# A change to a kernel

A Trainium2 kernel in raw Bass. Each change is traced through the code before it is run; then its result is given, and at the end why.

## The inputs

From the reference program:

~~~python
kernel_name = 'mk_seq_preln_d1_jaxref_r4_7e21e1'
~~~

The reference program's inputs, by name, type and shape:

~~~text
L0_attn_x: float32 [8, 512, 256]
L0_attn_Wq: float32 [256, 256]
L0_attn_Wk: float32 [256, 256]
L0_attn_Wv: float32 [256, 256]
L0_attn_Wo: float32 [256, 256]
L0_attn_norm_w: float32 [256]
L0_ffn_gate_w: float32 [256, 8]
L0_ffn_dense_1_w: float32 [8, 1024, 256]
L0_ffn_dense_1_b: float32 [8, 1024]
L0_ffn_dense_2_w: float32 [8, 256, 512]
L0_ffn_dense_2_b: float32 [8, 256]
~~~

## The kernel

This version passes the check below. Parts that the changes do not touch are left out, as marked.

~~~python
import math
from contextlib import ExitStack
import concourse.bass as bass
from concourse import mybir
ALU = mybir.AluOpType
ACT = mybir.ActivationFunctionType
AX = mybir.AxisListType.X
F32 = mybir.dt.float32
F16 = mybir.dt.float16
I32 = mybir.dt.int32
P = 128
NSEQ, L, D = 8, 512, 256
T = NSEQ * L
C = L // P
KD = D // P
NH = KD
HALF = P // 2
E, FF = 8, 512
FJ = FF // P
RT = 256
SR = RT // P
REGION = T + RT
SPARE = E * REGION
NT = 2 * T // RT + E - 1
ROW = 2 * D + 8
WORDS = ROW // 2
SX = 2.0 ** 11
SW = 2.0 ** 8
SH = 2.0 ** 8
ALPHA, LIMIT = 1.702, 9.0
SILU_MAX = ALPHA * LIMIT / (1 + math.exp(-ALPHA * LIMIT))
EPS_LN, EPS_RMS = 1e-5, 1e-6
WCH = 1024
W1COLS, W2COLS = E * KD * 2 * FF, E * FJ * D
NCH = (W1COLS + W2COLS) // WCH
CPS = NCH // NSEQ
SETUP, ROUTE_A, ROUTE_B, PLAN, WSTEPS = 12, 13, 10, 18, 4
CF = {}
_at = 0
for _name, _n in (("ident", P), ("mask", P), ("base", E), ("tie", E), ("eidx", E), ("tile", NT), ("tile_row", NT),
                  ("half", C), ("ones", E), ("low", 1), ("tok", T // P)):
    CF[_name] = (_at, _at + _n)
    _at += _n
CFN = _at
class Seq:
    def __init__(self, j, c, unroll=2):
        self.j, self.c = j, c
        self.n = unroll * j + c
        self.par = c % 2
        self.half = unroll // 2 * j + c // 2
    def upto(self, per, count=None):
        return self.n * per + (per if count is None else count)
    def upto_half(self, per):
        return self.half * per + per
class Tile(Seq):
    def __init__(self, j, c):
        super().__init__(j, c, 4)
        self.slot = c % 4
        self.turn = j + c // 4
def build_kernel(nc, x, wqkv, wo, norm_w, gate_w, we, b1, b2, cf, ch, pad, out):
    rows_dram = nc.dram_tensor("dispatched_rows", (SPARE + REGION, WORDS), I32).ap()
    with ExitStack() as ctx:
        def sb(name, shape, dt=F32):
            return ctx.enter_context(nc.sbuf_tensor(name, shape, dt))
        def sem(name):
            return ctx.enter_context(nc.semaphore(name))
# ... lines 67 to 77 left out
        xs = sb("xs", [P, 2, C, D])
        xr = sb("xr", [P, C, D])
        xhl = sb("xhl", [P, 2, C, D], F16)
        xT = sb("xT", [P, 2, KD, L], F16)
        ff = sb("ff", [P, NH * L])
        kk = sb("kk", [P, NH, L])
# ... lines 84 to 91 left out
        ots = sb("ots", [P, NH, L])
        xn2 = sb("xn2", [P, C, D])
        x2T = sb("x2T", [P, KD, L])
        rows = sb("rows", [P, 2, C, ROW], F16)
        st = sb("st", [P, C, 6])
        st2 = sb("st2", [P, C, 6])
# ... lines 98 to 113 left out
        dest = sb("dest", [P, 2, 2, C], I32)
# ... lines 115 to 123 left out
        ps = ctx.enter_context(nc.psum_tensor("ps", [P, 8, 512], F32))
        def bank(i):
            return ps[:, i, :]
        def bank16(i):
            return ps[:, i, :].bitcast(F16)
        def const(name):
            a, b = CF[name]
            return cfs[:, a:b]
        identh, upper, ones16 = chs[:, 0:P], chs[:, P:2 * P], chs[:, 2 * P:3 * P]
        ident = const("ident")
        names = """x_in0 x_in1 xr_in x2_out small_in wq_in wo_in const_in st_in0 st_in1 pads_in pad_out zero_out
            setup split_high split_low we_scaled we_high we_low
            ln1_stats ln1_mv ln1_var rstd1 xn_ready xh_ready xl_ready t1_done xT_ready kp_done qp_done vp_done
            sig_k dec_ready sig_q v_ready scan_prep scan_done mid_done rmid_done e_done q_done qt_ready re_done kt_ready
            a_done at_ready kt_done kts_ready kv_done sm_ready ot_done ots_ready sq_ready ss_done ssv_ready rms_ready
            y_done x2_ready ln2_stats ln2_mv ln2_var rstd2 xn2_ready rowhi_ready rowlo_ready x2t_done x2T_ready lg_done
            route_a wsig_ready rk_done route_b tok_ready disp0 disp1 plan_done
            xg_in0 xg_in1 xg_in2 xg_in3 tx_done xtc_ready g1_done sv_ready h_ready g2_done y_ready meta_ready w_ready added held""".split()
        S = {n: sem(n) for n in names}
        x_in, disp, st_in = ([S[f"{n}{i}"] for i in range(2)] for n in ("x_in", "disp", "st_in"))
        xg_in = [S[f"xg_in{i}"] for i in range(4)]
        rows32 = rows[:].bitcast(F32)
        rows_i = rows[:].bitcast(I32)
        wq_stage = qt[:].rearrange("p a h l -> p (a h l)")[:, 0:3 * KD * D]
        def flat(t):
            names = " ".join("abcde"[:len(t.shape) - 1])
            return t[:].rearrange(f"p {names} -> p ({names})") if len(t.shape) > 2 else t[:]
        def row_buffer(t, i):
            return t[:, i.slot // 2, i.slot % 2 * SR:(i.slot % 2 + 1) * SR]
        def xTm(i):
            return flat(xT)[:, i.par * 4 * RT:(i.par + 1) * 4 * RT].rearrange("p (q t) -> p q t", t=RT)
        def silu_of(i):
            return flat((kk, qq)[i.par]).rearrange("p (q t) -> p q t", t=RT)
        def value_of(i):
            return flat((ff, at)[i.par]).rearrange("p (q t) -> p q t", t=RT)
        def hhl(i):
            return flat((ots, xn2)[i.par]).bitcast(F16).rearrange("p (a q t) -> p a q t", a=2, t=RT)
        def y_of(i):
            return flat(x2T)[:, i.par * SR * D:(i.par + 1) * SR * D].rearrange("p (s d) -> p s d", d=D)
        block = ctx.enter_context(nc.Block())
        x_v = x.rearrange("(s p) d -> p s d", p=P)
        out_v = out.rearrange("(s p) d -> p s d", p=P)
        def wait(eng, name, value):
            if isinstance(value, int) and value <= 0:
                return
            eng.wait_ge(S[name] if isinstance(name, str) else name, value)
        def wait_apart(eng, *waits):
            for name, v in waits:
                wait(eng, name, v)
                if not isinstance(v, int):
                    eng.sem_inc(S["held"], 1)
        def pipelined(eng, first, last, one, unroll=2):
            assert (last - first + 1) % unroll == 0
            with eng.Fori(0, (last - first + 1) // unroll) as j:
                for u in range(unroll):
                    one(j, first + u)
        def stages(c):
            return [0 <= q < NSEQ for q in (c + 2, c + 1, c, c - 1)]
        def iterations(eng, one):
            for c in (-2, -1, 0):
                one(0, c)
            pipelined(eng, 1, 4, one)
            for c in range(5, NSEQ + 1):
                one(0, c)
        @block.sync
        def _(sp):
            sp.dma_start(cfs[:], cf).then_inc(S["const_in"], 16)
            sp.dma_start(xs[:, 0], x_v[:, 0:C]).then_inc(x_in[0], 16)
            sp.dma_start(chs[:], ch).then_inc(S["const_in"], 16)
            sp.dma_start(qt[:].rearrange("p a h l -> p (a h l)")[:, 0:3 * KD * D], wqkv).then_inc(S["wq_in"], 16)
            sp.dma_start(xs[:, 1], x_v[:, C:2 * C]).then_inc(x_in[1], 16)
            sp.dma_start(wos[:], wo).then_inc(S["wo_in"], 16)
            sp.dma_start(nws[:], norm_w).then_inc(S["wo_in"], 16)
            sp.dma_start(gws[:], gate_w).then_inc(S["small_in"], 16)
            sp.dma_start(b1s[:], b1).then_inc(S["small_in"], 16)
            for p in range(2):
                sp.dma_start(vv[p:p + 1].rearrange("p a c d -> p (a c d)"), b2).then_inc(S["small_in"], 16)
            sp.dma_start(pads[:], pad).then_inc(S["pads_in"], 16)
            sp.dma_start(xr[:], x_v[:, 0:C]).then_inc(S["xr_in"], 16)
            sp.wait_ge(S["pads_in"], 16)
            sp.dma_start(rows_dram[SPARE:SPARE + RT, :].rearrange("(s p) n -> p s n", p=P), pads[:]).then_inc(S["pad_out"], 16)
            sp.wait_ge(S["setup"], 1)
            sp.dma_start(out_v[:, T // P:T // P + SR, :], resets[:, 0:SR * D].rearrange("p (s d) -> p s d", d=D)).then_inc(S["zero_out"], 16)
            def weights_in(m, slot):
                wait_apart(sp, ("we_low", m - 1))
                sp.dma_start(wst[:, slot], we[:, bass.ds(m * WCH, WCH)]).then_inc(st_in[slot], 16)
            weights_in(0, 0)
            weights_in(1, 1)
            def one(j, c):
                b = Seq(j, c)
                if 0 <= c:
                    for q in range(CPS if c < NSEQ - 1 else CPS - 2):
                        weights_in(b.n * CPS + 2 + q, (CPS * c + q) % 2)
                    wait_apart(sp, ("x2_ready", b.upto(C)))
                    sp.dma_start(out_v[:, bass.ds(b.n * C, C)], xr[:]).then_inc(S["x2_out"], 16)
                if c + 3 < NSEQ:
                    a = Seq(j, c + 3)
                    wait_apart(sp, ("xl_ready", b.upto(1, 2)),
                                   ("ss_done", b.upto(1)))
                    sp.dma_start(xs[:, a.par], x_v[:, bass.ds(a.n * C, C)]).then_inc(x_in[a.par], 16)
                if 0 <= c < NSEQ - 1:
                    wait_apart(sp, ("x2_out", b.upto(16)), ("xn2_ready", b.upto(C)))
                    a = Seq(j, c + 1)
                    sp.dma_start(xr[:], x_v[:, bass.ds(a.n * C, C)]).then_inc(S["xr_in"], 16)
            one(0, -1)
            one(0, 0)
            pipelined(sp, 1, 4, one)
            for c in range(5, NSEQ):
                one(0, c)
            sp.wait_ge(S["plan_done"], PLAN)
            for e in range(E):
                row = sp.value_load(plani[0:1, 2, e:e + 1], min_val=0, max_val=SPARE - RT)
                sp.dma_start(rows_dram[bass.ds(row, RT), :].rearrange("(s p) n -> p s n", p=P), pads[:]).then_inc(S["pad_out"], 16)
            sp.wait_ge(S["pad_out"], 16 * (E + 1))
            for i in range(2):
                sp.wait_ge(disp[i], 16 * 2 * C * NSEQ // 2)
            def tile_in(j, c):
                i = Tile(j, c)
                wait_apart(sp, ("tx_done", i.upto(1, -3)),
                               ("meta_ready", i.upto(2, -6)))
                row = sp.value_load(roff[0:1, bass.ds(i.n, 1)], min_val=0, max_val=SPARE)
                sp.dma_start(row_buffer(rows_i, i), rows_dram[bass.ds(row, RT), :].rearrange("(s p) n -> p s n", p=P)).then_inc(xg_in[i.slot], 16)
            for c in range(7):
                tile_in(0, c)
            pipelined(sp, 7, NT - 1, tile_in, 4)
            sp.wait_ge(S["x2_out"], 16 * NSEQ)
            sp.wait_ge(S["zero_out"], 16)
            sp.wait_ge(S["added"], 32 * NT)
        @block.tensor
        def _(pe):
            def chunk(c):
                return slice(c * P, (c + 1) * P)
            def transposed_x(b, part):
                wait(pe, "xT_ready", b.upto(2, 0))
                wait(pe, "x2_ready", b.upto(C, -C))
                wait(pe, ("xh_ready", "xl_ready")[part], b.upto(1))
                for k in range(KD):
                    for c in range(C):
                        mm = pe.transpose(bank16(part)[:, k * L + c * P:k * L + (c + 1) * P],
                                          xhl[:, part, c, k * P:(k + 1) * P], identh)
                mm.then_inc(S["t1_done"], 1)
            def three(o, lhs, rhs):
                terms = [(k, a, c) for k in range(KD) for a, c in ((0, 0), (0, 1), (1, 0))]
                for n, (k, a, c) in enumerate(terms):
                    mm = pe.matmul(o, lhs(a, k), rhs(c, k), start=n == 0, stop=n == len(terms) - 1)
                return mm
            def project_heads(b, which, name):
                for h in range(NH):
                    if which == 1:
                        wait(pe, "v_ready", b.upto(2, h - 1))
                        if h == 0:
                            wait(pe, "xT_ready", b.upto(2))
                    else:
                        wait(pe, "sig_k", b.upto(2 * NH, 2 * h + 2))
                    three(bank(2 + h), lambda a, k: wp[:, a, which, k, h * P:(h + 1) * P],
                          lambda a, k: xT[:, a, k, :]).then_inc(S[name], 1)
            def project_v(b):
                for pair in range(2):
                    wait(pe, "q_done", b.upto(NH, pair + 1))
                    for c in range(2 * pair, 2 * pair + 2):
                        mm = three(bank(2 + pair)[:, c % 2 * D:(c % 2 + 1) * D],
                                   lambda a, k: xT[:, a, k, chunk(c)], lambda a, k: wp[:, a, 2, k, :])
                    mm.then_inc(S["vp_done"], 1)
            def scores(b):
                wait(pe, "kt_ready", b.upto(1))
                wait(pe, "qt_ready", b.upto(1))
                wait(pe, "ssv_ready", b.upto(1, 0))
                wait(pe, "route_b", b.upto(ROUTE_B, 2 - 2 * ROUTE_B))
                for h in range(NH):
                    for c in range(C):
                        mm = pe.matmul(bank(4 + h)[:, chunk(c)], kk[:, h, chunk(c)], qt[:, b.par, h, chunk(c)],
                                       start=True, stop=True)
                    mm.then_inc(S["a_done"], 1)
            def keys(b):
                for h in range(NH):
                    wait(pe, "sq_ready", b.upto(NH, h + 1 - NH))
                    for c in range(C - 1):
                        mm = pe.transpose(bank(6 + h)[:, chunk(c)], kk[:, h, chunk(c)], ident)
                    mm.then_inc(S["kt_done"], 1)
            def states(b):
                wait(pe, "at_ready", b.upto(2 * NH))
                wait(pe, "kts_ready", b.upto(NH))
                wait(pe, "v_ready", b.upto(2))
                for h in range(NH):
                    for c in range(C - 1):
                        mm = pe.matmul(bank(4 + h)[:, chunk(c)], kTs[:, h, c, :], vv[:, b.par, c, h * P:(h + 1) * P],
                                       start=True, stop=True)
                mm.then_inc(S["kv_done"], 1)
            def outputs(b):
                wait(pe, "sm_ready", b.upto(5))
                for h in range(NH):
                    for c in range(C):
                        mm = pe.matmul(bank(6 + h)[:, chunk(c)], vv[:, b.par, c, h * P:(h + 1) * P], at[:, h, c, :],
                                       start=True, stop=c == 0)
                        if c:
                            mm = pe.matmul(bank(6 + h)[:, chunk(c)], sm[:, c - 1, h, :], qt[:, b.par, h, chunk(c)],
                                           start=False, stop=True)
                    mm.then_inc(S["ot_done"], 1)
            def squares(b):
                wait(pe, "sq_ready", b.upto(NH))
                for c in range(C):
                    for h in range(NH):
                        mm = pe.matmul(bank(4)[:, c:c + 1], xs[:, 1 - b.par].rearrange("p c d -> p (c d)")[:, h * L + c * P:h * L + (c + 1) * P],
                                       const("ones")[:, 0:1], start=h == 0, stop=h == NH - 1)
                mm.then_inc(S["ss_done"], 1)
            def mixed(b, last):
                if not last:
                    wait(pe, "xT_ready", b.upto(2, 4))
                wait(pe, "x2T_ready", b.upto(KD, 0))
                for c in range(C):
                    for h in range(NH):
                        mm = pe.matmul(bank(c // 2)[:, c % 2 * D:(c % 2 + 1) * D], ots[:, h, chunk(c)], wos[:, h, :],
                                       start=h == 0, stop=h == NH - 1)
                    if c % 2:
                        mm.then_inc(S["y_done"], 1)
            def transposed_x2(b, last):
                wait(pe, "xn2_ready", b.upto(C))
                if not last:
                    wait(pe, "xT_ready", b.upto(2, 6))
                for k in range(KD):
                    for c in range(C):
                        mm = pe.transpose(bank(k)[:, chunk(c)], xn2[:, c, k * P:(k + 1) * P], ident)
                    mm.then_inc(S["x2t_done"], 1)
            def gates(b, last=False):
                wait(pe, "x2T_ready", b.upto(KD))
                if not last:
                    wait(pe, "sm_ready", b.upto(5, 10))
                for c in range(C):
                    for k in range(KD):
                        mm = pe.matmul(bank(5)[:, c * E:(c + 1) * E], x2T[:, k, chunk(c)], gws[:, k, :],
                                       start=k == 0, stop=k == KD - 1)
                mm.then_inc(S["lg_done"], 1)
            def ranks(b):
                wait(pe, "route_a", b.upto(ROUTE_A))
                for c in range(C):
                    for d in range(c + 1):
                        mm = pe.matmul(bank(5)[:, 64 + c * E:64 + (c + 1) * E], upper if d == c else ones16, msel[:, d, :],
                                       start=d == 0, stop=d == c)
                for d in range(C):
                    mm = pe.matmul(bank(5)[:, 128:128 + E], ones16, msel[:, d, :], start=d == 0, stop=d == C - 1)
                mm.then_inc(S["rk_done"], 1)
            def one(j, c):
                n, p, m, r = stages(c)
                a1, a, b, z = (Seq(j, c + 2 - q) for q in range(4))
                if r:
                    transposed_x2(z, last=not p)
                if p:
                    project_heads(a, 1, "kp_done")
                if r:
                    gates(z, last=not m)
                if m:
                    outputs(b)
                if r:
                    ranks(z)
                if p:
                    project_heads(a, 0, "qp_done")
                if m:
                    squares(b)
                    mixed(b, last=not p)
                if p:
                    project_v(a)
                    scores(a)
                    keys(a)
                if n:
                    transposed_x(a1, 0)
                if p:
                    states(a)
                if n:
                    transposed_x(a1, 1)
            pe.wait_ge(S["const_in"], 32)
            pe.wait_ge(S["small_in"], 64)
            pe.wait_ge(S["split_low"], 1)
            pe.wait_ge(S["setup"], SETUP)
            iterations(pe, one)
            def tile_transposed(i):
                wait(pe, xg_in[i.slot], i.turn * 16 + 16)
                wait(pe, "xtc_ready", i.upto(1, -1))
                for part in range(2):
                    for k in range(KD):
                        for s in range(SR):
                            mm = pe.transpose(bank16(4 + i.par)[:, (2 * part + k) * RT + s * P:(2 * part + k) * RT + (s + 1) * P],
                                              row_buffer(rows, i)[:, s, part * D + k * P:part * D + (k + 1) * P], identh)
                mm.then_inc(S["tx_done"], 1)
            def up(i, e):
                pe.wait_ge(S["xtc_ready"], i.upto(1))
                for j in range(FJ):
                    wait(pe, "sv_ready", i.upto(2 * FJ, 2 * j + 2 - 2 * FJ))
                    for g in range(2):
                        terms = [(k, a, c) for k in range(KD) for a, c in ((0, 0), (0, 1), (1, 0))]
                        for n, (k, a, c) in enumerate(terms):
                            lhs = wes[:, a, bass.ds(e * (KD * 2 * FF) + (k * 2 * FF + g * FF + j * P), P)]
                            mm = pe.matmul(bank(j)[:, g * RT:(g + 1) * RT], lhs, xTm(i)[:, 2 * c + k, :],
                                           start=n == 0, stop=n == len(terms) - 1)
                    mm.then_inc(S["g1_done"], 1)
            def down(i, e):
                pe.wait_ge(S["h_ready"], i.upto(4))
                wait(pe, "y_ready", i.upto(SR, -SR))
                for s in range(SR):
                    o = bank(6 + i.par)[:, s * D:(s + 1) * D]
                    pe.matmul(o, ones2[0:2, :], b2s[0:2, bass.ds(e * D, D)], start=True, stop=False)
                    for j in range(FJ):
                        for a, c in ((0, 0), (1, 0), (0, 1)):
                            rhs = wes[:, c, bass.ds(e * (FJ * D) + (W1COLS + j * D), D)]
                            mm = pe.matmul(o, hhl(i)[:, a, j, s * P:(s + 1) * P], rhs, start=False, stop=j == FJ - 1 and (a, c) == (0, 1))
                mm.then_inc(S["g2_done"], 1)
            def tile(j, c, t=True, u=True, d=True):
                i = Tile(j, c)
                if t:
                    tile_transposed(Tile(j, c + 1))
                if u:
                    up(i, pe.value_load(etab[0:1, bass.ds(i.n, 1)], min_val=0, max_val=E - 1))
                if d:
                    z = Tile(j, c - 1)
                    down(z, pe.value_load(etab[0:1, bass.ds(z.n, 1)], min_val=0, max_val=E - 1))
            tile(0, -1, u=False, d=False)
            tile(0, 0, d=False)
            for c in range(1, 5):
                tile(0, c)
            pipelined(pe, 5, NT - 3, tile, 4)
            tile(0, NT - 2)
            tile(0, NT - 1, t=False)
            tile(0, NT, t=False, u=False)
        @block.scalar
        def _(act):
            act.wait_ge(S["wq_in"], 16)
            act.activation(wq_stage, wq_stage, ACT.Copy, scale=SW).then_inc(S["split_high"], 1)
            act.wait_ge(S["split_high"], 1)
            act.activation(wp[:, 0].rearrange("p q k d -> p (q k d)"), wq_stage, ACT.Copy).then_inc(S["split_high"], 1)
            def split_weights(b, q, slot):
                m = b.n * CPS + q
                act.wait_ge(st_in[slot], (CPS * b.j + (CPS * b.c + q) // 2) * 16 + 16)
                act.activation(wst[:, slot], wst[:, slot], ACT.Copy, scale=SW).then_inc(S["we_scaled"], 1)
                act.wait_ge(S["we_scaled"], m + 1)
                act.activation(wes[:, 0, bass.ds(m * WCH, WCH)], wst[:, slot], ACT.Copy).then_inc(S["we_high"], 1)
            def high(a):
                wait(act, "xn_ready", a.upto(C))
                wait(act, "t1_done", a.upto(2, -1))
                act.activation(xhl[:, 0], xs[:, a.par], ACT.Copy).then_inc(S["xh_ready"], 1)
            def one(j, c):
                n, p, m, r = stages(c)
                a1, a, b, z = (Seq(j, c + 2 - q) for q in range(4))
                slot = lambda q: (CPS * c + q) % 2
                if r:
                    for k in range(KD):
                        act.wait_ge(S["x2t_done"], z.upto(KD, k + 1))
                        wait(act, "lg_done", z.upto(1, 0))
                        act.activation(x2T[:, k], bank(k), ACT.Copy).then_inc(S["x2T_ready"], 1)
                if p:
                    for h in range(NH):
                        act.wait_ge(S["kp_done"], a.upto(NH, h + 1))
                        if h == 0:
                            wait(act, "kt_ready", a.upto(1, 0))
                        act.activation(ff[:, h * L:(h + 1) * L], bank(2 + h), ACT.Sigmoid, scale=1 / (SX * SW)).then_inc(S["sig_k"], 1)
                        wait(act, "kt_done", a.upto(NH, 0))
                        act.activation(kk[:, h], bank(2 + h), ACT.Sigmoid, scale=-1 / (SX * SW)).then_inc(S["sig_k"], 1)
                    act.wait_ge(S["sig_k"], a.upto(2 * NH))
                    act.activation(ff[:], ff[:], ACT.Sigmoid).then_inc(S["dec_ready"], 1)
                if m:
                    split_weights(b, 0, slot(0))
                    sq = xs[:, 1 - b.par].rearrange("p c d -> p (c d)")
                    for h in range(NH):
                        act.wait_ge(S["ot_done"], b.upto(NH, h + 1))
                        wait(act, "y_done", b.upto(2, 0))
                        act.activation(ots[:, h], bank(6 + h), ACT.Copy).then_inc(S["ots_ready"], 1)
                        act.activation(sq[:, h * L:(h + 1) * L], bank(6 + h), ACT.Square).then_inc(S["sq_ready"], 1)
                if r:
                    act.wait_ge(S["route_a"], z.upto(ROUTE_A))
                    for i, sign in enumerate((1, -1)):
                        act.activation(wsig[:, i], rc[:, 6], ACT.Sigmoid, scale=sign / SX).then_inc(S["wsig_ready"], 1)
                if p:
                    for h in range(NH):
                        act.wait_ge(S["qp_done"], a.upto(NH, h + 1))
                        wait(act, "qt_ready", a.upto(1, 0))
                        act.activation(qq[:, h], bank(2 + h), ACT.Sigmoid, scale=1 / (SX * SW)).then_inc(S["sig_q"], 1)
                if m:
                    for q in range(1, CPS):
                        split_weights(b, q, slot(q))
                if p:
                    for pair in range(2):
                        act.wait_ge(S["vp_done"], a.upto(2, pair + 1))
                        act.activation(vv[:, a.par, 2 * pair:2 * pair + 2].rearrange("p c d -> p (c d)"), bank(2 + pair), ACT.Copy,
                                       scale=1 / (SX * SW)).then_inc(S["v_ready"], 1)
                if n:
                    wait(act, "xn_ready", a1.upto(C))
                    wait(act, "t1_done", a1.upto(2, -1))
                    act.activation(xhl[:, 0], xs[:, a1.par], ACT.Copy).then_inc(S["xh_ready"], 1)
                if p:
                    for h in range(NH):
                        wait(act, "kt_done", a.upto(NH, h + 1))
                        act.activation(kTs[:, h], bank(6 + h)[:, 0:(C - 1) * P].rearrange("p (c t) -> p c t", t=P),
                                       ACT.Copy).then_inc(S["kts_ready"], 1)
                if n:
                    for part in range(2):
                        wait(act, "t1_done", a1.upto(2, part + 1))
                        wait(act, "vp_done", a1.upto(2, 0))
                        act.activation(xT[:, part], bank16(part).rearrange("p (k t) -> p k t", t=L), ACT.Copy)\
                            .then_inc(S["xT_ready"], 1)
                if m:
                    act.wait_ge(S["xn2_ready"], b.upto(C))
                    wait(act, disp[b.par], b.half * (2 * C * 16))
                    act.activation(rows[:, b.par, :, 0:D], xn2[:], ACT.Copy).then_inc(S["rowhi_ready"], 1)
            act.wait_ge(S["setup"], SETUP)
            for c in range(-2, 3):
                one(0, c)
            pipelined(act, 3, 4, one)
            for c in range(5, NSEQ + 1):
                one(0, c)
            def tile(j, c, t=True, u=True):
                i = Tile(j, c)
                if t:
                    a = Tile(j, c + 1)
                    act.wait_ge(S["tx_done"], a.upto(1))
                    wait(act, "g1_done", a.upto(FJ, -FJ))
                    act.activation(xTm(a), bank16(4 + a.par).rearrange("p (q t) -> p q t", t=RT), ACT.Copy).then_inc(S["xtc_ready"], 1)
                if u:
                    e = act.value_load(etab[0:1, bass.ds(i.n, 1)], min_val=0, max_val=E - 1)
                    wait(act, "h_ready", i.upto(4, -4))
                    for q in range(FJ):
                        act.wait_ge(S["g1_done"], i.upto(FJ, q + 1))
                        act.activation(silu_of(i)[:, q, :], bank(q)[:, 0:RT], ACT.Silu, bias=b1s[:, bass.ds(e * 2 * FJ + q, 1)],
                                       scale=ALPHA / (SX * SW)).then_inc(S["sv_ready"], 1)
                        act.activation(value_of(i)[:, q, :], bank(q)[:, RT:2 * RT], ACT.Identity,
                                       bias=b1s[:, bass.ds(e * 2 * FJ + (FJ + q), 1)],
                                       scale=SH / (ALPHA * SX * SW)).then_inc(S["sv_ready"], 1)
            tile(0, -1, u=False)
            tile(0, 0)
            for c in range(1, 5):
                tile(0, c)
            pipelined(act, 5, NT - 3, tile, 4)
            tile(0, NT - 2)
            tile(0, NT - 1, t=False)
        @block.vector
        def _(dve):
            def row_stats(b, src, st_, mv_, stats_sem, mv_sem):
                for c in range(C):
                    dve.bn_stats(st_[:, c, :], src[:, c, :]).then_inc(S[stats_sem], 1)
                wait_apart(dve, (S[stats_sem], b.upto(C)))
                for c in range(C):
                    dve.bn_aggr(mv_[:, c, :], st_[:, c, :]).then_inc(S[mv_sem], 1)
            def stats1(a):
                dve.wait_ge(x_in[a.par], a.upto_half(16))
                row_stats(a, xs[:, a.par], st, mv1, "ln1_stats", "ln1_mv")
            def normalise1(a):
                dve.wait_ge(S["rstd1"], a.upto(1))
                for c in range(C):
                    dve.tensor_scalar(xs[:, a.par, c], xs[:, a.par, c], mv1[:, c, 0:1], rs1[:, c:c + 1], ALU.subtract, ALU.mult)\
                        .then_inc(S["xn_ready"], 1)
            def low1(a):
                dve.wait_ge(S["xh_ready"], a.upto(1))
                wait(dve, "t1_done", a.upto(2, 0))
                dve.tensor_tensor(xhl[:, 1], xs[:, a.par], xhl[:, 0], ALU.subtract).then_inc(S["xl_ready"], 1)
            def decays(a):
# ... lines 576 to 593 left out
            def keys_queries(a):
                for h in range(NH):
                    dve.wait_ge(S["sig_q"], a.upto(NH, h + 1))
                    dve.scalar_tensor_tensor(out=qq[:, h], in0=bank(2 + h), scalar=1 / (SX * SW), in1=qq[:, h],
                                             op0=ALU.mult, op1=ALU.mult).then_inc(S["q_done"], 1)
                dve.wait_ge(S["q_done"], a.upto(NH))
                dve.wait_ge(S["e_done"], a.upto(1))
                dve.tensor_tensor(flat(qt)[:, a.par * NH * L:(a.par + 1) * NH * L], flat(qq), ff[:], ALU.mult).then_inc(S["qt_ready"], 1)
                dve.wait_ge(S["qt_ready"], a.upto(1))
                dve.reciprocal(ff[:], ff[:]).then_inc(S["re_done"], 1)
            def masks(b):
                wait(dve, "ot_done", b.upto(NH, 0))
                m = const("mask")
                for h in range(NH):
                    dve.wait_ge(S["a_done"], b.upto(NH, h + 1))
                    sc = bank(4 + h).rearrange("p (c t) -> p c t", t=P)
                    dve.tensor_tensor(at[0:HALF, h], sc[0:HALF], m[0:HALF].unsqueeze(1).broadcast_to((HALF, C, P)), ALU.mult)\
                        .then_inc(S["at_ready"], 1)
                    dve.tensor_tensor(at[HALF:P, h, :, HALF:P], sc[HALF:P, :, HALF:P],
                                      m[HALF:P, HALF:P].unsqueeze(1).broadcast_to((HALF, C, HALF)), ALU.mult).then_inc(S["at_ready"], 1)
            def states(b):
                dve.wait_ge(S["kv_done"], b.upto(1))
                kv = ps[:, 4:4 + NH, :]
                g = lambda c: gg[:, :, c:c + 1].broadcast_to((P, NH, P))
                dve.tensor_tensor(sm[:, 0], kv[:, :, 0:P], g(0), ALU.mult).then_inc(S["sm_ready"], 1)
                for c in (1, 2):
                    dve.wait_ge(S["sm_ready"], b.upto(5, 2 * c - 1))
                    dve.tensor_tensor(smt[:], kv[:, :, c * P:(c + 1) * P], sm[:, c - 1], ALU.add).then_inc(S["sm_ready"], 1)
                    dve.wait_ge(S["sm_ready"], b.upto(5, 2 * c))
                    dve.tensor_tensor(sm[:, c], smt[:], g(c), ALU.mult).then_inc(S["sm_ready"], 1)
            def over_experts(v):
                return v.unsqueeze(2).broadcast_to((P, C, E))
            def over_tokens(v):
                return v.unsqueeze(1).broadcast_to((P, C, E))
            def chain(name, z, per):
                k = [0]
                def step(ins, hold=True):
                    ins.then_inc(S[name], 1)
                    k[0] += 1
                    if hold:
                        dve.wait_ge(S[name], z.upto(per, k[0]) if z else k[0])
                    return k[0]
                return step, k
            def route_a(z):
                dve.wait_ge(S["lg_done"], z.upto(1))
                step, k = chain("route_a", z, ROUTE_A)
                logits = bank(5)[:, 0:C * E].rearrange("p (c e) -> p c e", e=E)
                for n, src in ((0, logits), (1, rt[:, 2])):
                    step(dve.tensor_reduce(rc[:, 2 * n], src, AX, ALU.max))
                    step(dve.tensor_tensor(rt[:, 0], src, over_experts(rc[:, 2 * n]), ALU.is_equal))
                    step(dve.tensor_tensor(rt[:, 0], rt[:, 0], over_tokens(const("tie")), ALU.mult))
                    step(dve.tensor_reduce(rc[:, 2 * n + 1], rt[:, 0], AX, ALU.max))
                    step(dve.tensor_tensor(rt[:, 1 + 2 * n], rt[:, 0], over_experts(rc[:, 2 * n + 1]), ALU.is_equal))
                    if n == 0:
                        step(dve.scalar_tensor_tensor(out=rt[:, 2], in0=rt[:, 1], scalar=-3e38, in1=logits, op0=ALU.mult, op1=ALU.add))
                step(dve.tensor_tensor(rc[:, 6], rc[:, 0], rc[:, 2], ALU.subtract), hold=False)
                step(dve.tensor_tensor(msel[:], rt[:, 1], rt[:, 3], ALU.add), hold=False)
                assert k[0] == ROUTE_A
            def route_b(z):
                dve.wait_ge(S["rk_done"], z.upto(1))
                step, k = chain("route_b", z, ROUTE_B)
                rank = bank(5)[:, 64:64 + C * E].rearrange("p (c e) -> p c e", e=E)
                step(dve.tensor_tensor(rt[:, 4], rank, over_tokens(cnt[:]), ALU.add))
                step(dve.tensor_tensor(cnt[:], cnt[:], bank(5)[:, 128:128 + E], ALU.add))
                for n in range(2):
                    step(dve.tensor_tensor(rt[:, 5], rt[:, 4], rt[:, 1 + 2 * n], ALU.mult))
                    step(dve.tensor_reduce(rc[:, 4 + n], rt[:, 5], AX, ALU.add))
                step(dve.tensor_copy(dest[:, z.par], rc[:, 4:6]), hold=False)
                dve.wait_ge(S["wsig_ready"], z.upto(2))
                words = rows32[:, z.par]
                step(dve.tensor_scalar(words[:, :, D + 3], rc[:, 1], -1.0, float(E), ALU.mult, ALU.add), hold=False)
                step(dve.tensor_scalar(words[:, :, D + 1], wsig[:, 1], 1 / (SH * SW), None, ALU.mult))
                step(dve.scalar_tensor_tensor(out=words[:, :, D + 2], in0=wsig[:, 0], scalar=1 / (SH * SW), in1=words[:, :, D + 1],
                                              op0=ALU.mult, op1=ALU.subtract), hold=False)
                assert k[0] == ROUTE_B
            def residual(b):
                dve.wait_ge(S["rms_ready"], b.upto(1))
                dve.wait_ge(S["xr_in"], b.upto(16))
                for c in range(C):
                    if c % 2 == 0:
                        dve.wait_ge(S["y_done"], b.upto(2, c // 2 + 1))
                    dve.scalar_tensor_tensor(out=xr[:, c], in0=bank(c // 2)[:, c % 2 * D:(c % 2 + 1) * D], scalar=rms[:, c:c + 1],
                                             in1=xr[:, c], op0=ALU.mult, op1=ALU.add).then_inc(S["x2_ready"], 1)
            def normalise2(b):
                dve.wait_ge(S["rstd2"], b.upto(1))
                wait(dve, "x2t_done", b.upto(KD, 0))
                wait(dve, "rowlo_ready", b.upto(1, 0))
                for c in range(C):
                    dve.tensor_scalar(xn2[:, c], xr[:, c], mv2[:, c, 0:1], rs2[:, c:c + 1], ALU.subtract, ALU.mult)\
                        .then_inc(S["xn2_ready"], 1)
            def one(j, c):
                n, p, m, r = stages(c)
                a1, a, b, z = (Seq(j, c + 2 - q) for q in range(4))
                if m:
                    states(b)
                if n:
                    stats1(a1)
                if r:
                    route_a(z)
                if p:
                    decays(a)
                if r:
                    route_b(z)
                if m:
                    dve.wait_ge(S["ss_done"], b.upto(1))
                    dve.tensor_scalar(ssv[:], bank(4)[:, 0:C], 1 / D, EPS_RMS, ALU.mult, ALU.add).then_inc(S["ssv_ready"], 1)
                if p:
                    keys_queries(a)
                if n:
                    normalise1(a1)
                if m:
                    residual(b)
                if m:
                    dve.wait_ge(S["x2_ready"], b.upto(C))
                    row_stats(b, xr, st2, mv2, "ln2_stats", "ln2_mv")
                if p:
                    masks(a)
                if n:
                    low1(a1)
                if m:
                    normalise2(b)
            step, k = chain("setup", None, 0)
            step(dve.memset(resets[:], 0.0), hold=False)
            step(dve.memset(at[HALF:P, :, :, 0:HALF], 0.0), hold=False)
            step(dve.memset(ones2[:], SW), hold=False)
            dve.wait_ge(S["const_in"], 32)
            dve.wait_ge(S["small_in"], 64)
            dve.wait_ge(S["wo_in"], 32)
            step(dve.tensor_copy(cnt[:], const("base")), hold=False)
            for h in range(NH):
                step(dve.tensor_scalar(wos[:, h], wos[:, h], nws[:, h:h + 1], None, ALU.mult), hold=False)
            b1v = b1s[:].rearrange("p (e g j) -> p e g j", g=2, j=FJ)
            step(dve.tensor_scalar(b1v[:, :, 0], b1v[:, :, 0], ALPHA, None, ALU.mult), hold=False)
            step(dve.tensor_scalar(b1v[:, :, 1], b1v[:, :, 1], 1.0, SH / ALPHA, ALU.add, ALU.mult), hold=False)
            b2v = flat(vv)[0:2, :]
            step(dve.tensor_scalar(b2v, b2v, SH, None, ALU.mult))
            step(dve.tensor_copy(b2s[:], b2v))
            step(dve.scalar_tensor_tensor(out=b2s[:], in0=b2s[:], scalar=cfs[0:2, CF["low"][0]:CF["low"][1]], in1=b2v,
                                          op0=ALU.mult, op1=ALU.add), hold=False)
            dve.wait_ge(S["zero_out"], 16)
            step(dve.memset(resets[:, 0:1], 0.0), hold=False)
            assert k[0] == SETUP
            dve.wait_ge(S["split_high"], 2)
            dve.tensor_tensor(wp[:, 1].rearrange("p q k d -> p (q k d)"), wq_stage, wp[:, 0].rearrange("p q k d -> p (q k d)"),
                              ALU.subtract).then_inc(S["split_low"], 1)
            iterations(dve, one)
            step, k = chain("plan_done", None, 0)
            ptile = flat(x2T)[:, 0:3 * NT * E].rearrange("p (a t e) -> p a t e", a=3, e=E)
            cols = lambda v: v.unsqueeze(1).broadcast_to((P, NT, E))
            tiles = lambda v: v.unsqueeze(2).broadcast_to((P, NT, E))
# ... lines 744 to 793 left out
        def _(pool):
            pool.wait_ge(S["const_in"], 32)
            def rstd(b, mv_, var_sem, out_, out_sem, mv_sem):
                wait_apart(pool, (S[mv_sem], b.upto(C)))
                pool.tensor_scalar(pw[:, 0], mv_[:, :, 1], EPS_LN, None, ALU.add).then_inc(S[var_sem], 1)
                pool.wait_ge(S[var_sem], b.upto(2, 1))
                pool.tensor_tensor(pw[:, 1], pw[:, 0], const("half"), ALU.pow).then_inc(S[var_sem], 1)
                wait_apart(pool, (S[var_sem], b.upto(2)))
                pool.tensor_scalar(out_[:], pw[:, 1], SX, None, ALU.mult).then_inc(S[out_sem], 1)
            def one(j, c):
                n, p, m, r = stages(c)
                a1, a, b, z = (Seq(j, c + 2 - q) for q in range(4))
                if r:
                    wait_apart(pool, ("rowhi_ready", z.upto(1)))
                    pool.tensor_tensor(rows[:, z.par, :, D:2 * D], xn2[:], rows[:, z.par, :, 0:D], ALU.subtract).then_inc(S["rowlo_ready"], 1)
                    at_ = CF["tok"][0]
                    pool.tensor_copy(rows_i[:, z.par, :, D], cfs[:].bitcast(I32)[:, bass.ds(z.n * C + at_, C)]).then_inc(S["tok_ready"], 1)
                if n:
                    rstd(a1, mv1, "ln1_var", rs1, "rstd1", "ln1_mv")
                def low_parts(q):
                    m, slot = b.n * CPS + q, (CPS * c + q) % 2
                    pool.wait_ge(S["we_high"], m + 1)
                    pool.tensor_tensor(wes[:, 1, bass.ds(m * WCH, WCH)], wst[:, slot], wes[:, 0, bass.ds(m * WCH, WCH)],
                                       ALU.subtract).then_inc(S["we_low"], 1)
                if m:
                    low_parts(0)
                if r:
                    wait_apart(pool, ("route_b", z.upto(ROUTE_B)), ("rowlo_ready", z.upto(1)), ("tok_ready", z.upto(1)))
                    for c_ in range(C):
                        for i in range(2):
                            pool.indirect_dma_start(rows_dram, bass.IndirectOffsetOnAxis(ap=dest[:, z.par, i, c_:c_ + 1], axis=0),
                                                    rows_i[:, z.par, c_, :], None).then_inc(disp[z.par], 16)
                if m:
                    pool.wait_ge(S["ssv_ready"], b.upto(1))
                    pool.tensor_tensor(rms[:], ssv[:], const("half"), ALU.pow).then_inc(S["rms_ready"], 1)
                if p:
                    pool.wait_ge(S["re_done"], a.upto(1))
                    pool.tensor_tensor(flat(kk), flat(kk), ff[:], ALU.mult).then_inc(S["kt_ready"], 1)
                if m:
                    for q in range(1, CPS):
                        low_parts(q)
                    rstd(b, mv2, "ln2_var", rs2, "rstd2", "ln2_mv")
            iterations(pool, one)
            pool.wait_ge(S["plan_done"], PLAN)
            pool.wait_ge(S["x2_out"], 16 * NSEQ)
            pool.wait_ge(S["zero_out"], 16)
            def tile(j, c, u=True, d=True):
                i, z = Tile(j, c), Tile(j, c - 1)
                if u:
# ... lines 843 to 847 left out
                    pool.wait_ge(S["meta_ready"], i.upto(2))
                    ef = pt[:, 0, bass.ds(i.n, 1)].broadcast_to((P, SR))
                    same, w = wrow[:, i.slot, 0], wrow[:, i.slot, 1]
                    pool.tensor_tensor(same, m[:, :, 2], ef, ALU.subtract).then_inc(S["w_ready"], 1)
# ... lines 852 to 857 left out
                if d:
                    wait_apart(pool, ("y_ready", z.upto(SR)),
                                     ("added", z.upto(32, 0)))
                    for s in range(SR):
                        pool.indirect_dma_start(out, bass.IndirectOffsetOnAxis(ap=token[:, z.slot, s:s + 1], axis=0),
                                                y_of(z)[:, s], None, compute_op=ALU.add).then_inc(S["added"], 16)
            tile(0, 0, d=False)
# ... lines 865 to 870 left out
def constants():
# ... lines 872 to 874 left out
    def put(name, v):
        a, b = CF[name]
        cf[:, a:b] = v
# ... lines 878 to 883 left out
    put("tile_row", np.arange(NT) * RT - SPARE)
    put("half", -0.5)
    put("ones", 1.0)
    put("low", -1.0 * (p[:, None] == 1))
# ... lines 888 to 894 left out
def kernel(L0_attn_x, L0_attn_Wq, L0_attn_Wk, L0_attn_Wv, L0_attn_Wo, L0_attn_norm_w, L0_ffn_gate_w,
# ... lines 896 to 899 left out
    def halves(w):
        return np.asarray(w).T.reshape(KD, P, D).transpose(1, 0, 2)
# ... lines 902 to 914 left out
    args = [nc.dram_tensor(n, a.shape, mybir.dt.from_np(a.dtype), kind="ExternalInput").ap() for n, a in arrays.items()]
    args.append(nc.dram_tensor("out", (T + RT, D), F32, kind="ExternalOutput").ap())
    build_kernel(nc, *args)
    got = run_bass_kernel_spmd(nc, [arrays], core_ids=[0]).results[0]["out"]
    return got[0:T].reshape(NSEQ, L, D)
~~~

## The check

Each version is built for the chip and then run in the instruction-level simulator with its race detector on. The run must end, and the outputs must be finite and agree with the reference within bounds. A version can fail by a data race, a semaphore race, a deadlock, NaN or inf, wrong values, a read of memory that it has not written, or a refusal by the build. The simulator fills memory that was never written with NaN and refuses most reads of bytes that still belong to an earlier tile.

## Change 1, to the kernel above

~~~diff
--- before.py
+++ after.py
@@ -211,16 +211,20 @@
             weights_in(1, 1)
             def one(j, c):
                 b = Seq(j, c)
-                if 0 <= c:
-                    for q in range(CPS if c < NSEQ - 1 else CPS - 2):
+                def weights(q):
+                    if 0 <= c and c * CPS + q + 2 < NCH:
                         weights_in(b.n * CPS + 2 + q, (CPS * c + q) % 2)
-                    wait_apart(sp, ("x2_ready", b.upto(C)))
-                    sp.dma_start(out_v[:, bass.ds(b.n * C, C)], xr[:]).then_inc(S["x2_out"], 16)
+                weights(0)
                 if c + 3 < NSEQ:
                     a = Seq(j, c + 3)
                     wait_apart(sp, ("xl_ready", b.upto(1, 2)),
                                    ("ss_done", b.upto(1)))
                     sp.dma_start(xs[:, a.par], x_v[:, bass.ds(a.n * C, C)]).then_inc(x_in[a.par], 16)
+                if 0 <= c:
+                    wait_apart(sp, ("x2_ready", b.upto(C)))
+                    sp.dma_start(out_v[:, bass.ds(b.n * C, C)], xr[:]).then_inc(S["x2_out"], 16)
+                weights(1)
+                weights(2)
                 if 0 <= c < NSEQ - 1:
                     wait_apart(sp, ("x2_out", b.upto(16)), ("xn2_ready", b.upto(C)))
                     a = Seq(j, c + 1)
@@ -382,14 +386,15 @@
                     mixed(b, last=not p)
                 if p:
                     project_v(a)
+                if n:
+                    transposed_x(a1, 0)
+                if p:
                     scores(a)
                     keys(a)
                 if n:
-                    transposed_x(a1, 0)
+                    transposed_x(a1, 1)
                 if p:
                     states(a)
-                if n:
-                    transposed_x(a1, 1)
             pe.wait_ge(S["const_in"], 32)
             pe.wait_ge(S["small_in"], 64)
             pe.wait_ge(S["split_low"], 1)
@@ -459,6 +464,11 @@
                 wait(act, "xn_ready", a.upto(C))
                 wait(act, "t1_done", a.upto(2, -1))
                 act.activation(xhl[:, 0], xs[:, a.par], ACT.Copy).then_inc(S["xh_ready"], 1)
+            def transposed(a, part):
+                wait(act, "t1_done", a.upto(2, part + 1))
+                wait(act, "vp_done", a.upto(2, 0))
+                act.activation(xT[:, part], bank16(part).rearrange("p (k t) -> p k t", t=L), ACT.Copy)\
+                    .then_inc(S["xT_ready"], 1)
             def one(j, c):
                 n, p, m, r = stages(c)
                 a1, a, b, z = (Seq(j, c + 2 - q) for q in range(4))
@@ -468,6 +478,8 @@
                         act.wait_ge(S["x2t_done"], z.upto(KD, k + 1))
                         wait(act, "lg_done", z.upto(1, 0))
                         act.activation(x2T[:, k], bank(k), ACT.Copy).then_inc(S["x2T_ready"], 1)
+                    wait(act, disp[z.par], z.half * (2 * C * 16))
+                    act.activation(rows[:, z.par, :, 0:D], xn2[:], ACT.Copy).then_inc(S["rowhi_ready"], 1)
                 if p:
                     for h in range(NH):
                         act.wait_ge(S["kp_done"], a.upto(NH, h + 1))
@@ -507,21 +519,15 @@
                     wait(act, "xn_ready", a1.upto(C))
                     wait(act, "t1_done", a1.upto(2, -1))
                     act.activation(xhl[:, 0], xs[:, a1.par], ACT.Copy).then_inc(S["xh_ready"], 1)
+                if n:
+                    transposed(a1, 0)
                 if p:
                     for h in range(NH):
                         wait(act, "kt_done", a.upto(NH, h + 1))
                         act.activation(kTs[:, h], bank(6 + h)[:, 0:(C - 1) * P].rearrange("p (c t) -> p c t", t=P),
                                        ACT.Copy).then_inc(S["kts_ready"], 1)
                 if n:
-                    for part in range(2):
-                        wait(act, "t1_done", a1.upto(2, part + 1))
-                        wait(act, "vp_done", a1.upto(2, 0))
-                        act.activation(xT[:, part], bank16(part).rearrange("p (k t) -> p k t", t=L), ACT.Copy)\
-                            .then_inc(S["xT_ready"], 1)
-                if m:
-                    act.wait_ge(S["xn2_ready"], b.upto(C))
-                    wait(act, disp[b.par], b.half * (2 * C * 16))
-                    act.activation(rows[:, b.par, :, 0:D], xn2[:], ACT.Copy).then_inc(S["rowhi_ready"], 1)
+                    transposed(a1, 1)
             act.wait_ge(S["setup"], SETUP)
             for c in range(-2, 3):
                 one(0, c)
@@ -650,6 +656,7 @@
                 step(dve.tensor_tensor(msel[:], rt[:, 1], rt[:, 3], ALU.add), hold=False)
                 assert k[0] == ROUTE_A
             def route_b(z):
+                dve.wait_ge(S["rowhi_ready"], z.upto(1))
                 dve.wait_ge(S["rk_done"], z.upto(1))
                 step, k = chain("route_b", z, ROUTE_B)
                 rank = bank(5)[:, 64:64 + C * E].rearrange("p (c e) -> p c e", e=E)
@@ -706,10 +713,10 @@
                 if m:
                     dve.wait_ge(S["x2_ready"], b.upto(C))
                     row_stats(b, xr, st2, mv2, "ln2_stats", "ln2_mv")
-                if p:
-                    masks(a)
                 if n:
                     low1(a1)
+                if p:
+                    masks(a)
                 if m:
                     normalise2(b)
             step, k = chain("setup", None, 0)
~~~

### Trace

1. Hunks in order.
- SP `one`: `weights(q)` replaces the chunk loop. Chunk q=0 goes first, then the `xs` load, the `x2_out` store, chunks 1 and 2, and the `xr` load. Touches wst, st_in, we_low, xs, x_in, xr, x2_out.
- PE `one`: `transposed_x(a1, 0)` moves before `scores`/`keys`, part 1 before `states`. Touches banks 0 and 1, t1_done.
- ACT: helper `transposed` holds the old waits and copy.
- ACT r block: the `rows` high write now runs for z, one iteration later, without its `xn2_ready` wait.
- ACT tail: `transposed(a1, 0)` before the kTs copies, part 1 after; old rows write removed.
- DVE `route_b`: added wait on `rowhi_ready`.
- DVE `one`: `low1(a1)` before `masks(a)`.

2. Chunk arithmetic. W1COLS = 8·2·1024 = 16384 and W2COLS = 8·4·256 = 8192, so NCH = 24 and CPS = 3. Old code at c=7 loaded only q=0, m=23. New test `c * CPS + q + 2 < NCH`: c=7, q=0 gives 23 (loaded), q=1 gives 24 (not). In the loop c is 1 or 2 with j 0 or 1, so real n reaches 4 and m at most 16; the test uses c alone and is true there, as it should be. Slots keep `(CPS * c + q) % 2`. At c=-1 nothing loads. The same 24 chunks go to the same slots.

3. Can the new SP order starve the weights? Iteration n on ACT needs chunks 3n, 3n+1, 3n+2. They come from weights(1) and weights(2) of n-1 and weights(0) of n. weights(0) waits `we_low` at 3n+1, which Pool reaches with `low_parts(0)` of iteration n, on chunk 3n, already loaded. It precedes the `ss_done` and `x2_ready` waits, so chunk 3n+2 does not depend on them. weights(2) waits for 3n+3, met by Pool's `low_parts(2)`, before `rstd(b, mv2)`. For n=0: chunks 0 and 1 are preloaded, weights(0) loads 2 after we_low 1, weights(1) loads 3 after 2, weights(2) loads 4 after 3. No cycle: `xr` for n+1 still comes last and is needed only by `residual` of n+1.

4. The `xs` load used to follow the `x2_ready` wait. Is something lost? It writes parity (c+3)%2, the buffer of sequence c+1 and of `sq` for b. `xl_ready` at n+2 covers low1(c+1), and that waited on `xh_ready`, so ACT's read is covered. `ss_done` at n+1 covers PE's reads of `sq`, and PE waited on `sq_ready`, so ACT's Square writes are covered. Nobody else reads that parity then; `low1(a1)` uses the other one. The store of xr keeps its own `x2_ready` wait, and the reload still waits `x2_out` and `xn2_ready`. Each st_in slot is reloaded only after `we_low`, so two loads of one slot never overlap on one semaphore.

5. PE part 0. It waits `xT_ready` 2·(c+2), `x2_ready` 4·(c+1), `xh_ready` c+3. Middle trip c=3 (a1=5): 10, 16, 6. x2_ready 16 means residual(3) has read banks 0 and 1 after `mixed(3)`. Do scores feed residual, making a cycle? residual needs y_done, rms_ready, xr_in; on DVE the earlier work includes ssv, keys_queries and normalise1, on Pool dispatch(z) and the wait for ssv_ready. None waits on a_done of sequence 4. xh_ready 6 comes after ACT's vv copies, whose vp_done comes from `project_v`, still earlier on PE. The wait is reachable.

6. Bank use: part 0 writes bank 0, part 1 bank 1, scores 4 and 5, keys 6 and 7. ACT may read bank 0 while PE writes bank 1; the Trainium skill places collisions in one bank and quadrant, so these are apart. The next writer of bank 0, `transposed_x2` at c+1, waits `xT_ready` z.upto(2, 6) = 2c+6, which includes both copies of a1. `scores` keeps its `ssv_ready` and `route_b` waits; the latter is 10(c-1)+2, the second step of route_b(z), and no step was added to that chain. Bank 5 is therefore read before it is overwritten.

7. ACT copies. `transposed(a1, 0)` waits t1_done 2·a1.n+1 and vp_done 2·a1.n, so project_v(a) has finished with xT. Then kTs waits kt_done, then part 1 waits 2·a1.n+2. PE order is part 0, scores, keys, part 1, states; ACT order is xh, copy 0, kTs, copy 1. They run in step. At c=-2 no p work exists and vp_done is 0, skipped.

8. DVE `low1(a1)` before `masks(a)`. It waits `xh_ready` and t1_done 2·a1.n, the previous sequence's two transposes, so xhl[:, 1] is free. It does not use anything masks produced. This move is necessary: PE's part 1 needs xl_ready and precedes states, but scores precede part 1, so masks are reachable too. states waits at_ready from masks, after low1. At the other extreme, c=-1, low1(1) waits xh_ready 2 and t1_done 2, the latter given at c=-2. xhl[:, 0] is rewritten by xh(a1) only after xn_ready of a1, which follows low1(a) on DVE.

9. Rows high. The removed wait is `xn2_ready`. Now ACT has first waited x2t_done for both k; PE raised that after `wait(pe, "xn2_ready", b.upto(C))`, so xn2 is written. Is xn2 overwritten too soon? `normalise2` waits rowlo_ready b.n, Pool's rowlo waits rowhi z.upto(1), so the chain covers ACT's read. Buffer reuse: disp[z.par] at z.half·128. For z=2, half=1, value 128: eight dispatches of sequence 0. For z=7, half=3, value 384: sequences 1, 3, 5. Later increments on that parity need rowhi(z), so only the right ones can meet the wait.

10. Would that disp wait hang ACT? Dispatch of z-2 is issued by Pool two iterations earlier and needs route_b(z-2), not anything of the present ACT iteration. At c=8 only r holds: x2T(7), rowhi(7), ranks, route_b(7), dispatch(7) follow in order. The eighth rowhi increment exists because ACT runs `range(5, NSEQ + 1)`.

11. `dest[:, z.par]` is the delicate reuse. Formerly rowhi(z) came before x2T on ACT, so lg_done, route_a and rk_done ordered the write after dispatch of z-2. Now x2T precedes the disp wait, so that chain no longer covers it. The added `dve.wait_ge(S["rowhi_ready"], z.upto(1))` restores it, before the copy into dest and the words of rows. ACT's rowhi comes before kp sigmoids and needs nothing from route_b(z), so no cycle; decays(a), earlier on DVE, waits on ACT work after rowhi, also free of route_b. The inside of decays is left out, but its place in the order is unchanged. Pool's token write waits rowhi as well.

12. Tail. The tile phase reuses xn2 and rows. DVE's route_b(7) waited on rowhi 8, and SP waits all of disp before filling rows. Parts of tile and the plan are left out and untouched.

13. Weighing: no operand or shape is new, space is unchanged. The riskiest access is the write of `dest` and row words against the dispatch of z-2, closed by the new `rowhi_ready` wait; second is the early `xs` load, closed by `ss_done` with `xl_ready`. No cycle was found in steps 3, 5, 7, 8, 10 and 11. The forecast is a pass.

Verdict before the run: it passes the check (chance of passing: 89 in 100).

### Result

The version passed the check.

## Why change 1 passed

A near version failed with a data race:

~~~text
RaceCondition: Single-core race (core 0)
WRITE(dest) without proper synchronization with prior op READ(dest) that updates disp0 to 272, but this WRITE only waited on disp0 >= 256.
Prior Instruction I-8811 :  PL DMACopy out=[dt.int32@dispatched_rows_set:[[260, 39168], [1, 260]]] in=[dt.int32@rows_set:[[2080, 128], [1, 260]], dt.int32@dest_set:[[16, 128], [1, 1]], R[Pool_last_index_8809]] queue=qPoolDynamic mode=Copy oob_is_err=True cce_op=AluOpType.bypass single_packet=False ant_dge_precooked=False  update:S[disp0]+=16
Current Instruction I-8115 : DVE TensorCopy wait:S[route_b]>=66 out=[dt.int32@dest_set:[[16, 128], [1, 8]]] in=[dt.float32@rc_set+16:[[32, 128], [1, 8]]]  update:S[route_b]++1
~~~

From that version to this one:

~~~diff
--- before.py
+++ after.py
@@ -657,4 +657,5 @@
                 assert k[0] == ROUTE_A
             def route_b(z):
+                dve.wait_ge(S["rowhi_ready"], z.upto(1))
                 dve.wait_ge(S["rk_done"], z.upto(1))
                 step, k = chain("route_b", z, ROUTE_B)
~~~

The weakest place is `dest`. `route_b(z)` overwrites `dest[:, z.par]`, which the indirect DMAs of sequence z-2 still read as offsets; no printed line of DVE waits on `disp`.

ACT does, before `rowhi_ready`: `wait(act, disp[z.par], z.half * (2 * C * 16))`. Before the change that wait stood ahead of the x2T copies, so x2T_ready, `lg_done` and `route_a` carried it to DVE. Now it follows them, and `wsig_ready` is awaited only after the `dest` copy.

In the near version the copy waits route_b 66 = 6·10 + 6, so z = 6. DVE's knowledge was `disp0 >= 256`, which is what rowhi(4) waits for; the first DMA of sequence 4 brings it to 272. z = 6 is c = 7, the first trip with a z where `if p` skips `decays`, which likely carried the order for earlier z (its lines are left out).

The added `dve.wait_ge(S["rowhi_ready"], z.upto(1))` makes DVE inherit 3·128 = 384, all dispatches of sequences 0, 2 and 4. It adds no cycle, since rowhi(z) needs nothing of route_b(z). The rule, that a wait for its completion count lets a DMA's source be overwritten, follows the message; the Trainium skill likewise gives that semaphore as the ordering available.

On a chip. No chip run of this version is shown, and a pass in the simulator leaves that open.

The trace in hindsight. The forecast was right. Step 11 decided it: it named the `dest` reuse, the chain lost when x2T moved ahead of the `disp` wait, and the new wait; the near run confirms that.

Step 8 is false in "This move is necessary": `masks(a)` waits on `a_done` of scores and on `ot_done` of the sequence before, both of which PE issues before part 1, so masks before `low1` closes no cycle either. The other counts hold on recounting.

Steps 11 and 12 leaned on left-out lines for the inside of `decays` and the tile phase. The pass settles in the simulator the early `xs` load, the regrouped weight chunks and the later rows write.

To carry over. When a wait on one engine is moved behind the instruction whose semaphore carried it to another engine, check every buffer the second engine reuses on that inherited order, especially in the last trips where stages drop out.
